# A change to a kernel

A Trainium2 kernel in raw Bass. Each change is traced through the code before it is run; then its result is given, and at the end why.

## The inputs

From the reference program:

~~~python
kernel_name = 'mk_vit_tower_cls_d1_tok_img1024_r4_01a92c'
~~~

The reference program's inputs, by name, type and shape:

~~~text
x: float32 [16, 96, 96, 3]
cls_tok: float32 [1, 1, 256]
L0_tok_W_proj: float32 [256, 768]
L0_tok_b_proj: float32 [256]
L0_tok_pos_emb: float32 [36, 256]
L0_attn_Wq: float32 [256, 256]
L0_attn_Wk: float32 [256, 256]
L0_attn_Wv: float32 [256, 256]
L0_attn_Wo: float32 [256, 256]
L0_attn_bo: float32 [256]
L0_attn_betas: float32 [1, 4, 1, 1]
L0_attn_mem: float32 [4, 64, 64]
L0_attn_z: float32 [4, 64, 1]
L0_ffn_ln_gamma: float32 [256]
L0_ffn_ln_beta: float32 [256]
L0_ffn_router_w: float32 [8, 256]
L0_ffn_w12: float32 [8, 2048, 256]
L0_ffn_w3: float32 [8, 256, 1024]
~~~

## The kernel

This version passes the check below. Parts that the changes do not touch are left out, as marked.

~~~python
from contextlib import ExitStack
import numpy as np
import concourse.bass as bass
from concourse import mybir
F32 = mybir.dt.float32
F32R = mybir.dt.float32r
BF16 = mybir.dt.bfloat16
U32 = mybir.dt.uint32
ALU = mybir.AluOpType
ACT = mybir.ActivationFunctionType
AX_X = mybir.AxisListType.X
P = 128
D = 256
KD = D // P
IMAGES, SIDE, PATCH, CHANNELS = 16, 96, 16, 3
NPATCH = (SIDE // PATCH) ** 2
S = NPATCH + 1
T = IMAGES * S
KE = PATCH * PATCH * CHANNELS // P
IMG_PER_GROUP = P // S
G_ROWS = IMG_PER_GROUP * S
# ... lines 22 to 28 stand in the diff
CAP = -(-T * TOPK * 5 // (4 * EXPERTS))
NS = CAP
TILE_SLOTS = (P, NS - P)
LANES = (P, 48)
ROW = 288
TOP_AT, TOPI_AT, TOKEN_AT = D, D + 8, D + 16
AREA = 640
# ... lines 36 to 40 left out
MASKED = -3.0e38
def vit_tower(nc, xT, wpT, pos_cls, bias_rows, wqkvoT, bo, betas, mem_diag, z4, gamma, beta, routerT, w12T, w3T,
              c_mask, c_before, c_ident, c_token, c_head, c_expert, c_area, out):
    with ExitStack() as ctx:
        def sb(name, shape, dt=F32):
            return ctx.enter_context(nc.sbuf_tensor(name, shape, dt))
        def sem(name):
            return ctx.enter_context(nc.semaphore(name))
        bank = [ctx.enter_context(nc.psum_tensor(f"bank{i}", [P, 512], F32)) for i in range(8)]
# ... lines 50 to 52 left out
        ident = sb("ident", [P, P])
# ... lines 54 to 73 left out
        def sb1(name, shape, dt=F32):
            return dense.enter_context(nc.sbuf_tensor(name, shape, dt))
        pos = sb1("pos", [G_ROWS, D])
        bias = sb1("bias", [G_ROWS, D])
        ident_bf = sb1("ident_bf", [G_ROWS, G_ROWS], BF16)
        mask_bf = sb1("mask_bf", [G_ROWS, G_ROWS], BF16)
        mask = sb1("mask", [G_ROWS, G_ROWS])
        before = sb1("before", [G_ROWS, G_ROWS])
        x_flat = sb1("x_flat", [P, GROUPS * KE * G_ROWS])
        x_sb = x_flat[:, :].rearrange("p (g k c) -> p g k c", g=GROUPS, k=KE)
        x_taken = [0]
        def in_x_space(rows, a, b, c):
            start = x_taken[0]
            x_taken[0] += a * b * c
            return x_flat[0:rows, start:start + a * b * c].rearrange("p (a b c) -> p a b c", a=a, b=b)
        wp_sb = sb1("wp_sb", [P, KE, D])
        w_sb = sb1("w_sb", [P, 4, KD, D])
        bo_b = sb1("bo_b", [G_ROWS, D])
        area_row = sb1("area_row", [1, EXPERTS])
        token_info = sb1("token_info", [G_ROWS, GROUPS])
# ... lines 94 to 102 stand in the diff
        hn = sb1("hn", [G_ROWS, GROUPS, D])
        TP = GROUPS * G_ROWS
        WP, XG = KE * D, KE * G_ROWS
        wp_hi = sb1("wp_hi", [P, KE, D], F32R)
        wp_lo = sb1("wp_lo", [P, KE, D], F32R)
        x_hi, x_lo = ([sb1(f"x_{n}{b}", [P, KE, G_ROWS], F32R)[:, :, :] for b in range(2)] for n in ("hi", "lo"))
        w_hi = sb1("w_hi", [P, 3, KD, D], F32R)
        w_lo = sb1("w_lo", [P, 3, KD, D], F32R)
        hnT_lo = sb1("hnT_lo", [P, KD, TP], F32R)
        hnT_hi = sb1("hnT_hi", [P, KD, TP], F32R)
        v_sb = sb1("v_sb", [G_ROWS, GROUPS, D])
        qT = sb1("qT", [P, 2, T])
        kT = sb1("kT", [P, 2, T])
# ... lines 116 to 124 stand in the diff
        negmax = sb1("negmax", [G_ROWS, GROUPS, HEADS])
        psums = sb1("psums", [G_ROWS, GROUPS, HEADS])
        aoT = in_x_space(P, 2, 2, G_ROWS)
        xnT = in_x_space(P, 2, KD, G_ROWS)
# ... lines 129 to 141 left out
        yT = sb("yT", [P, KD, NS])
        w_slot = sb("w_slot", [P, EXPERTS, 2])
        slot_token = sb("slot_token", [P, EXPERTS, 2], U32)
        yw = [[sb(f"yw{b}_{s}", [P, D]) for s in range(2)] for b in range(2)]
# ... lines 146 to 152 stand in the diff
        x_lo_done = sem("x_lo_done")
        w_hi_done = sem("w_hi_done")
        w_lo_done = sem("w_lo_done")
        hnT_lo_done = sem("hnT_lo_done")
# ... lines 157 to 159 left out
        in_attn = sem("in_attn")
# ... lines 161 to 163 left out
        h_copied = sem("h_copied")
# ... lines 165 to 172 left out
        qk_in_psum = sem("qk_in_psum")
        q_done = sem("q_done")
        k_done = sem("k_done")
        qneg_done = sem("qneg_done")
        qexp_done = sem("qexp_done")
        sq_done = sem("sq_done")
        gate_exp = sem("gate_exp")
# ... lines 180 to 185 stand in the diff
        gate_in_psum = sem("gate_in_psum")
        memgate_done = sem("memgate_done")
        mem_done = sem("mem_done")
# ... lines 189 to 233 left out
        def cols(g):
            return slice(g * G_ROWS, g * G_ROWS + ROWS[g])
        WIDE = [(m, n) for n in range(2) for m in range(2)]
# ... lines 237 to 243 stand in the diff
        ROUTER_BANKS = (7, 7, 7, 3, 2, 0)
        block = ctx.enter_context(nc.Block())
        @block.sync
        def _(sp):
            for g in range(2):
# ... lines 249 to 260 stand in the diff
            sp.dma_start(z_sb[:, :, :], z4).then_inc(in_attn, 16)
            sp.dma_start(mem_bd[:, :, :], mem_diag).then_inc(in_attn, 16)
            sp.dma_start(head_rows[:, :, :], c_head).then_inc(in_attn, 16)
            sp.dma_start(gamma_t[:, :], gamma).then_inc(in_ffn, 16)
            sp.dma_start(beta_t[:, :], beta).then_inc(in_ffn, 16)
            sp.dma_start(router_sb[:, :, :], routerT).then_inc(in_ffn, 16)
            sp.dma_start(before[:, :], c_before).then_inc(in_ffn, 16)
            sp.dma_start(expert_iota[:, :], c_expert.partition_broadcast(G_ROWS)).then_inc(in_ffn, 16)
            sp.dma_start(expert_of[:, :], c_expert.partition_broadcast(P)).then_inc(in_ffn, 16)
            sp.dma_start(area_row[:, :], c_area).then_inc(in_ffn, 16)
            sp.dma_start(token_info[:, :], c_token).then_inc(in_ffn, 16)
            sp.wait_ge(rows_cleared, 1)
# ... lines 273 to 276 left out
            for b in range(2):
                sp.dma_start(w12[b][:, :], w12T[b]).then_inc(w12_in[b], 16)
                sp.dma_start(w3[b][:, :, :], w3T[b]).then_inc(w3_in[b], 16)
            for g in range(GROUPS):
                sp.wait_ge(h2_done, g + 1)
                sp.dma_start(out[g * G_ROWS:g * G_ROWS + ROWS[g], :], h2[0:ROWS[g], g, :]).then_inc(h2_stored, 16)
# ... lines 283 to 298 left out
        def _(pe):
            E_BANK, T_BANK, V_BANK = (0, 1), (2, 3), (4, 5)
            def embed(g):
# ... lines 302 to 307 left out
                for k in range(KE):
# ... lines 309 to 313 left out
                    mm = pe.matmul(o, x_lo[g % 2][:, k, :], wp_hi[:, k, :], start=False, stop=(k == KE - 1))
                mm.then_inc(embed_done, 1)
            def turn_hn(g):
# ... lines 317 to 322 left out
                for k in range(KD):
                    tr = pe.transpose(bank[T_BANK[g % 2]][:, k * P:k * P + R], hn[0:R, g, k * P:(k + 1) * P], ident[0:R, 0:R])
                tr.then_inc(hnT_in_psum, 1)
            def value(g):
                full = slice(g * G_ROWS, (g + 1) * G_ROWS)
                pe.wait_ge(hnT_done, g + 1)
                pe.wait_ge(hnT_lo_done, g + 1)
                if g == 0:
                    pe.wait_ge(w_hi_done, 1)
                    pe.wait_ge(w_lo_done, 1)
# ... lines 333 to 335 left out
                for k in range(KD):
                    pe.matmul(o, hnT_hi[:, k, full], w_hi[:, 2, k, :], start=(k == 0), stop=False)
                    pe.matmul(o, hnT_hi[:, k, full], w_lo[:, 2, k, :], start=False, stop=False)
                    mm = pe.matmul(o, hnT_lo[:, k, full], w_hi[:, 2, k, :], start=False, stop=(k == KD - 1))
                mm.then_inc(v_in_psum, 1)
            def keep_warm(passes):
                pe.wait_ge(in_wp[0], 16)
                for n in range(passes):
# ... lines 344 to 350 stand in the diff
                    pe.matmul(o, w_hi[:, which, k, rows], hnT_hi[:, k, half(hf)], start=(k == 0), stop=False)
                    pe.matmul(o, w_hi[:, which, k, rows], hnT_lo[:, k, half(hf)], start=False, stop=False)
                    mm = pe.matmul(o, w_lo[:, which, k, rows], hnT_hi[:, k, half(hf)], start=False, stop=(k == KD - 1))
                mm.then_inc(qk_in_psum, 1)
            keep_warm(2)
            for t in range(GROUPS + 3):
                if t < GROUPS:
                    embed(t)
                if t == GROUPS + 1:
                    pe.wait_ge(w_hi_done, 2)
                    pe.wait_ge(w_lo_done, 2)
                    for n in range(2):
# ... lines 363 to 397 stand in the diff
                pe.wait_ge(k_done, 2 if g == 0 else 4)
                if g >= 2:
                    pe.wait_ge(exp_done, g - 1)
                for hh in range(2):
                    pe.matmul(bank[S_BANK[g % 2][hh]][0:R, 0:2 * R].rearrange("p (h c) -> p h c", h=2), ident_bf[:, 0:R],
                              mask_bf[:, 0:R].unsqueeze(1).broadcast_to([G_ROWS, 2, R]), start=True, stop=False, skip_group_check=True)
                for hd in range(HEADS):
                    rows = slice(HD * (hd % 2), HD * (hd % 2) + HD)
                    mm = pe.matmul(bank[S_BANK[g % 2][hd % 2]][0:R, (hd // 2) * R:(hd // 2 + 1) * R], qT[rows, hd // 2, cols(g)],
                                   kT[rows, hd // 2, cols(g)], start=False, stop=True, skip_group_check=True)
                mm.then_inc(s_in_psum, 1)
            def turn_probs(g):
# ... lines 410 to 416 stand in the diff
                    tr = pe.transpose(bank[PT_BANK][0:R, hd * R:(hd + 1) * R], probs[0:R, g % 2, hd, 0:R], ident[0:R, 0:R])
                tr.then_inc(pT_in_psum, 1)
            def attend(g):
                R = ROWS[g]
                pe.wait_ge(pT_done, g + 1)
                if g == 0:
                    pe.wait_ge(memgate_done, 4)
                if g >= 1:
                    pe.wait_ge(ao_done, g)
                for hd in range(HEADS):
                    rows = slice(HD * (hd % 2), HD * (hd % 2) + HD)
                    mm = pe.matmul(bank[PV_BANK][rows, (hd // 2) * R:(hd // 2 + 1) * R],
                                   v_sb[0:R, g, hd * HD:(hd + 1) * HD], probsT[0:R, g % 2, hd, 0:R], start=True, stop=True)
                mm.then_inc(pv_done, 1)
# ... lines 431 to 433 left out
            def project(g):
                R = ROWS[g]
                if g == 0:
                    pe.wait_ge(mem_done, 4)
# ... lines 438 to 443 stand in the diff
                                   start=(k == 0), stop=(k == 1))
                mm.then_inc(wo_done, 1)
            def turn_xn(g):
                R = ROWS[g]
# ... lines 448 to 453 left out
                for k in range(KD):
                    tr = pe.transpose(bank[ROUTER_BANKS[g]][:, k * P:k * P + R], rowbuf[0:R, g, k * P:(k + 1) * P], ident[0:R, 0:R])
                tr.then_inc(xnT_in_psum, 1)
            def route(g):
                R = ROWS[g]
                pe.wait_ge(xnT_done, g + 1)
                for k in range(KD):
                    mm = pe.matmul(bank[ROUTER_BANKS[g]][0:R, 2 * P:2 * P + EXPERTS], xnT[:, g % 2, k, 0:R],
                                   router_sb[:, k, :], start=(k == 0), stop=(k == KD - 1))
                mm.then_inc(logits_in_psum, 1)
            def count(g):
                R = ROWS[g]
                o = bank[ROUTER_BANKS[g]][0:R, 2 * P + EXPERTS:2 * P + 2 * EXPERTS]
                pe.wait_ge(logits_read, g + 1)
                pe.matmul(o, ones_bf[0:1, 0:R], area_bf[:, :], start=True, stop=False)
                for past in range(g):
                    pe.matmul(o, ones_bf[:, 0:R], hot[:, past, :], start=False, stop=False)
# ... lines 471 to 481 stand in the diff
                    order = ((6, route), (3, turn_probs), (4, project), (6, count), (5, turn_xn), (0, score), (3, attend))
                else:
                    order = ((3, turn_probs), (4, project), (3, attend), (6, route), (5, turn_xn), (6, count))
                for lag, stage in order:
                    if 0 <= t - lag < GROUPS and not (stage == score and t - lag < 2):
# ... lines 487 to 492 stand in the diff
                pe.wait_ge(rows_back[e], 48)
                if e >= 1:
                    pe.wait_ge(xb_done, KD * e)
                for k in range(KD):
                    for s, n in enumerate(TILE_SLOTS):
                        tr = pe.transpose(bank[XB_BANK][:, k * D + s * P:k * D + s * P + n], rows_in[0:n, e, s, k * P:(k + 1) * P],
                                          ident[0:n, 0:n])
                tr.then_inc(xT_in_psum, 1)
            def gate_up(e, fc):
# ... lines 502 to 508 left out
                for part in range(2):
                    o = bank[GU_BANK[step % len(GU_BANK)]][:, part * NS:(part + 1) * NS]
                    for k in range(KD):
                        mm = pe.matmul(o, w[:, part, k, :], xb[b][:, k, :], start=(k == 0), stop=(k == KD - 1))
                mm.then_inc(gate_up_in_psum, 1)
            def down(e, fc):
# ... lines 515 to 520 left out
                for k in range(KD):
                    mm = pe.matmul(bank[YT_BANK[k]][:, 0:NS], w3[e % 2][:, fc, k * P:(k + 1) * P], hid[:, step % 4, :],
                                   start=(fc == 0), stop=(fc == FC - 1))
                    if step == STEPS - 1 and k == 0:
                        mm.then_inc(last_half, 1)
                mm.then_inc(down_done, 1)
            def turn_y(e):
# ... lines 528 to 530 left out
                for s, n in enumerate(TILE_SLOTS):
                    for k in range(KD):
                        tr = pe.transpose(bank[Y_BANK][0:n, s * D + k * P:s * D + (k + 1) * P], yT[:, k, s * P:s * P + n], ident[:, :])
                tr.then_inc(y_in_psum, 1)
            def turn_last_y():
# ... lines 536 to 539 left out
                for s, n in enumerate(TILE_SLOTS):
                    for k in range(KD):
                        tr = pe.transpose(bank[(Y_BANK, XB_BANK)[s]][0:n, k * P:(k + 1) * P], yT[:, k, s * P:s * P + n], ident[:, :])
                    tr.then_inc(y_in_psum, 1)
            def keep_busy(passes):
                pe.wait_ge(w12_in[0], 16)
# ... lines 546 to 552 stand in the diff
                    gate_up(e, fc)
                    if fc >= 2:
                        down(e, fc - 2)
                    elif e >= 1:
# ... lines 557 to 565 left out
        def _(act):
            for n, ks in enumerate(WP_HALVES):
                act.dma_start(wp_sb[:, ks, :], wpT[:, ks, :]).then_inc(in_wp[n], 16)
            act.dma_start(ident[:, :], c_ident).then_inc(in_ident, 16)
            def copy_hnT(g):
# ... lines 571 to 574 left out
                act.activation(hnT_hi[:, :, cols(g)], bank[2 + g % 2][:, 0:2 * P].rearrange("p (k c) -> p k c", k=KD)[:, :, 0:R],
                               ACT.Copy).then_inc(hnT_done, 1)
            def copy_v(g):
                R = ROWS[g]
                act.wait_ge(v_in_psum, g + 1)
                act.activation(v_sb[0:R, g, :], bank[4 + g % 2][0:R, 0:D], ACT.Copy).then_inc(v_done, 1)
            def split_x(g):
                act.wait_ge(in_x[g], 16)
                if g >= 2:
                    act.wait_ge(embed_done, g - 1)
                act.activation(x_hi[g % 2], x_sb[:, g, :, :], ACT.Copy).then_inc(x_hi_done, 1)
            def split_wp(n):
# ... lines 587 to 595 stand in the diff
            split_x(1)
            split_w(2)
            for t in range(GROUPS + 3):
                if t + 2 < GROUPS:
# ... lines 600 to 640 stand in the diff
                if t >= 2:
                    act.wait_ge(pT_in_psum, t - 1)
                for hd in range(HEADS):
                    a = act.activation(probs[0:R, t % 2, hd, 0:R], bank[S_BANK[t % 2][hd % 2]][0:R, (hd // 2) * R:(hd // 2 + 1) * R], ACT.Exp,
                                       bias=negmax[0:R, t, hd:hd + 1], accum_out=psums[0:R, t, hd:hd + 1])
                a.then_inc(exp_done, 1)
            def copy_probsT(g):
# ... lines 648 to 651 left out
                act.activation(probsT[0:R, g % 2, :, 0:R], bank[PT_BANK][0:R, 0:HEADS * R].rearrange("p (h c) -> p h c", h=HEADS),
                               ACT.Copy).then_inc(pT_done, 1)
            def copy_xnT(g):
# ... lines 655 to 660 left out
                for k in range(KD):
                    a = act.activation(xnT[:, g % 2, k, 0:R], bank[ROUTER_BANKS[g]][:, k * P:k * P + R], ACT.Identity,
                                       scale=gamma_t[:, k:k + 1], bias=beta_t[:, k:k + 1])
                a.then_inc(xnT_done, 1)
            def copy_gate(n):
# ... lines 666 to 682 stand in the diff
                for k in range(KD):
                    act.activation(xb[e % 2][:, k, :], bank[XB_BANK][:, k * D:k * D + NS], ACT.Identity,
                                   scale=gamma_t[:, k:k + 1], bias=beta_t[:, k:k + 1]).then_inc(xb_done, 1)
            def weigh():
                act.wait_ge(gap_done, 1)
                act.activation(e1[:, :, :], gap[:, :, :], ACT.Exp).then_inc(e1_done, 1)
# ... lines 689 to 694 left out
            def take_yT(e):
# ... lines 696 to 698 left out
                for k in range(KD):
                    act.activation(yT[:, k, :], bank[YT_BANK[k]][:, 0:NS], ACT.Copy).then_inc(yT_done, 1)
            def outputs(e):
                b = e % 2
                act.wait_ge(y_in_psum, e + 1)
                for s, n in enumerate(TILE_SLOTS):
# ... lines 705 to 709 left out
                    act.activation(yw[b][s][0:n, :], bank[Y_BANK][0:n, s * D:(s + 1) * D], ACT.Copy,
                                   scale=w_slot[0:n, e, s:s + 1]).then_inc(yw_done[s], 1)
# ... lines 712 to 727 left out
            act.activation(yT[:, 0, :], bank[YT_BANK[0]][:, 0:NS], ACT.Copy).then_inc(yT_done, 1)
            act.wait_ge(y_in_psum, e + 1)
            act.wait_ge(scattered[e % 2][0], 16 * (e // 2))
            act.activation(yw[e % 2][0][0:P, :], bank[Y_BANK][0:P, 0:D], ACT.Copy, scale=w_slot[0:P, e, 0:1]).then_inc(yw_done[0], 1)
        @block.vector
        def _(dve):
            steps = [0]
            def then(ins):
                steps[0] += 1
                ins.then_inc(dve_step, 1)
# ... lines 738 to 744 stand in the diff
            dve.memset(hnT_lo[:, :, T:TP].bitcast(F32), 0.0)
            dve.memset(hnT_hi[:, :, T:TP].bitcast(F32), 0.0).then_inc(hnT_pad, 1)
            dve.memset(rows_in[:, :, :, :], 0.0).then_inc(rows_cleared, 1)
            def norm1(g):
                R = ROWS[g]
                dve.wait_ge(rstd1_done, g + 1)
                dve.tensor_scalar(hn[0:R, g, :], h[0:R, g, :], mv1[0:R, g, 0:1], rstd1[0:R, g:g + 1],
                                  ALU.subtract, ALU.mult).then_inc(hn_done, 1)
            def split_x(g):
                dve.wait_ge(x_hi_done, g + 1)
                dve.tensor_tensor(x_lo[g % 2], x_sb[:, g, :, :], x_hi[g % 2].bitcast(F32), ALU.subtract).then_inc(x_lo_done, 1)
            def split_hnT(g):
                R = ROWS[g]
                dve.wait_ge(hnT_done, g + 1)
                dve.tensor_tensor(hnT_lo[:, :, cols(g)], bank[2 + g % 2][:, 0:2 * P].rearrange("p (k c) -> p k c", k=KD)[:, :, 0:R],
                                  hnT_hi[:, :, cols(g)].bitcast(F32), ALU.subtract).then_inc(hnT_lo_done, 1)
            def split_wp(n):
                ks = WP_HALVES[n]
                dve.wait_ge(wp_hi_done, n + 1)
                dve.tensor_tensor(wp_lo[:, ks, :], wp_sb[:, ks, :], wp_hi[:, ks, :].bitcast(F32),
                                  ALU.subtract).then_inc(wp_lo_done, 1)
            def split_w(n):
                which = (2, 0, 1)[n]
                dve.wait_ge(w_hi_done, n + 1)
                dve.tensor_tensor(w_lo[:, which, :, :], w_sb[:, which, :, :], w_hi[:, which, :, :].bitcast(F32),
                                  ALU.subtract).then_inc(w_lo_done, 1)
# ... lines 771 to 776 left out
            for g in range(GROUPS):
# ... lines 778 to 781 left out
                dve.tensor_tensor(h[0:R, g, :], bank[g % 2][0:R, 0:D], pos[0:R, :], ALU.add).then_inc(h_copied, 1)
                dve.wait_ge(h_copied, g + 1)
                then(dve.bn_stats(stats[0:R, g, :], h[0:R, g, :]))
                then(dve.bn_aggr(mv1[0:R, g, :], stats[0:R, g, :]))
                dve.tensor_scalar(var1[0:R, g:g + 1], mv1[0:R, g, 1:2], EPS, None, ALU.add).then_inc(var1_done, 1)
                if g + 2 < GROUPS:
                    split_x(g + 2)
                if g in (0, 3, 4):
                    split_w((0, 3, 4).index(g))
                if g >= 2:
# ... lines 792 to 798 stand in the diff
            dve.wait_ge(in_ffn, 128)
            dve.wait_ge(rowbuf_set, 1)
            dve.tensor_copy(rowbuf[0:G_ROWS, :, TOKEN_AT], token_info[:, :])
            dve.tensor_copy(before_bf[:, :], before[:, :])
            dve.tensor_copy(area_bf[:, :], area_row[:, :])
            dve.wait_ge(gate_exp, 1)
            then(dve.tensor_scalar(gate[:, :], gate[:, :], 1.0, None, ALU.add))
            then(dve.reciprocal(gate[:, :], gate[:, :]))
# ... lines 807 to 819 stand in the diff
                for hh in range(2):
                    max_ins = dve.tensor_reduce(negmax[0:R, g, hh::2], bank[S_BANK[g % 2][hh]][0:R, 0:2 * R].rearrange("p (h c) -> p h c", h=2),
                                                AX_X, ALU.max)
# ... lines 823 to 836 stand in the diff
                then(dve.reciprocal(psums[0:R, g, :], psums[0:R, g, :]))
                then(dve.tensor_tensor(psums[0:R, g, :], psums[0:R, g, :], keep[0:R, :], ALU.mult))
                dve.tensor_tensor(probs[0:R, g % 2, :, 0:R], probs[0:R, g % 2, :, 0:R],
                                  psums[0:R, g, :].unsqueeze(2).broadcast_to([R, HEADS, R]), ALU.mult).then_inc(pn_done, 1)
            def add_memory(g):
                R = ROWS[g]
                dve.wait_ge(pv_done, g + 1)
                if g == 0:
                    dve.wait_ge(mem_done, 4)
                if g >= 2:
                    dve.wait_ge(wo_done, g - 1)
                dve.tensor_tensor(aoT[:, g % 2, :, 0:R], bank[PV_BANK][:, 0:2 * R].rearrange("p (m c) -> p m c", m=2),
                                  memT[:, :, cols(g)], ALU.add).then_inc(ao_done, 1)
            def residual(g):
                R = ROWS[g]
                dve.wait_ge(wo_done, g + 1)
                dve.tensor_tensor(h2[0:R, g, :], bank[WO_BANK][0:R, 0:D], h[0:R, g, :], ALU.add).then_inc(h2_done, 1)
# ... lines 854 to 856 left out
                dve.tensor_scalar(var2[0:R, g:g + 1], mv2[0:R, g, 1:2], 1.0 + EPS, EPS * EPS, ALU.mult, ALU.add).then_inc(var2_done, 1)
            def norm2(g):
                R = ROWS[g]
                dve.wait_ge(rstd2_done, g + 1)
                dve.tensor_scalar(rowbuf[0:R, g, 0:D], h2[0:R, g, :], mv2[0:R, g, 0:1], rstd2[0:R, g:g + 1],
                                  ALU.subtract, ALU.mult).then_inc(xn_done, 1)
            def rank(g):
# ... lines 864 to 872 left out
                then(dve.tensor_tensor(hots[0:R, :, :], expert_iota[0:R, :].unsqueeze(1).broadcast_to([R, 2, EXPERTS]),
                                       top_i[:, 0:2].unsqueeze(2).broadcast_to([R, 2, EXPERTS]), ALU.is_equal))
                dve.tensor_tensor(hot[0:R, g, :], hots[0:R, 0, :], hots[0:R, 1, :], ALU.add).then_inc(hot_done, 1)
            def send(g):
                R = ROWS[g]
                dve.wait_ge(count_done, g + 1)
                then(dve.tensor_tensor(placed[0:R, :, :], hots[0:R, :, :],
                                       bank[ROUTER_BANKS[g]][0:R, 2 * P + EXPERTS:2 * P + 2 * EXPERTS].unsqueeze(1).broadcast_to([R, 2, EXPERTS]), ALU.mult))
# ... lines 881 to 895 stand in the diff
                    for n in (2 * t - 4, 2 * t - 3):
                        memory_part(n, *WIDE[n])
            for b in range(2):
# ... lines 899 to 901 left out
            def slots_before():
# ... lines 903 to 908 left out
                dve.tensor_tensor(gap[:, :, :], rows_in[:, :, :, TOP_AT + 1], rows_in[:, :, :, TOP_AT], ALU.subtract).then_inc(gap_done, 1)
            def slots_after():
# ... lines 911 to 915 left out
                dve.tensor_tensor(w_slot[:, :, :], w_slot[:, :, :], e1[:, :, :], ALU.mult).then_inc(slots_done, 1)
# ... lines 917 to 936 left out
            dve.tensor_scalar(yw[e % 2][1][0:n, :], bank[XB_BANK][0:n, 0:D], w_slot[0:n, e, 1:2], None, ALU.mult).then_inc(yw_done[1], 1)
        @block.gpsimd
        def _(pool):
            pool.memset(rowbuf[:, :, :], 0.0).then_inc(rowbuf_set, 1)
            pool.wait_ge(in_pos, 32)
            pool.tensor_tensor(pos[:, :], pos[:, :], bias[:, :], ALU.add).then_inc(pos_done, 1)
# ... lines 943 to 947 left out
            def send(g):
                n = -(-ROWS[g] // 16) * 16
                pool.wait_ge(dest_done, g + 1)
                if g == 0:
                    pool.wait_ge(area_cleared, 16)
                for k in range(TOPK):
# ... lines 954 to 966 stand in the diff
                if e == 0:
                    pool.wait_ge(slots_done, 1)
                pool.indirect_dma_start(out=out, out_offset=bass.IndirectOffsetOnAxis(ap=slot_token[0:n, e, s:s + 1], axis=0),
                                        in_=yw[b][s][0:n, :], in_offset=None, bounds_check=T - 1, oob_is_err=False,
                                        compute_op=ALU.add).then_inc(scattered[b][s], 16)
# ... lines 972 to 978 left out
def _constants():
    q = np.arange(G_ROWS)
    seen = (q[:, None] // S == q[None, :] // S) & (q[:, None] >= q[None, :])
    mask = np.where(seen, 0, MASKED).astype(np.float32)
# ... lines 983 to 992 stand in the diff
    import concourse.bacc as bacc
    from concourse.bass_utils import run_bass_kernel_spmd
    side = SIDE // PATCH
    def to_partitions(a, k):
        return a.reshape(k, P, -1).transpose(1, 0, 2)
    patches = np.asarray(x).reshape(IMAGES, side, PATCH, side, PATCH, CHANNELS).transpose(0, 1, 3, 2, 4, 5).reshape(IMAGES, NPATCH, -1)
    tokens = np.pad(patches, ((0, 0), (1, 0), (0, 0))).reshape(T, -1)
    tokens = np.pad(tokens, ((0, GROUPS * G_ROWS - T), (0, 0))).reshape(GROUPS, G_ROWS, KE, P)
# ... lines 1001 to 1006 left out
    for n in range(HEADS):
        rows = slice(n % 2 * HD, (n % 2 + 1) * HD)
# ... lines 1009 to 1011 left out
    arrays = [
        tokens.transpose(0, 3, 2, 1),
        to_partitions(np.asarray(L0_tok_W_proj).T, KE),
        np.tile(image_rows, (IMG_PER_GROUP, 1)),
        np.tile(bias_rows, (IMG_PER_GROUP, 1)),
        np.stack([to_partitions(w, KD) for w in weights], axis=1),
# ... lines 1018 to 1033 left out
~~~

## The check

Each version is built for the chip and then run in the instruction-level simulator with its race detector on. The run must end, and the outputs must be finite and agree with the reference within bounds. A version can fail by a data race, a semaphore race, a deadlock, NaN or inf, wrong values, a read of memory that it has not written, or a refusal by the build. The simulator fills memory that was never written with NaN and refuses most reads of bytes that still belong to an earlier tile. The race detector takes semaphore waits and drains, with what follows from them, as order. Queue order serves between TensorE's matmuls and transposes, except in the row-tile case below; on another engine it does not order a compute instruction's write after an earlier compute instruction's read, whatever the distance. It also counts as data races, when nothing orders them, two engines on one PSUM bank and 32-partition quadrant, reads included; two matmuls from different row tiles of one tiling mode into one bank and quadrant; and two Pool instructions in which different Q7 cores both read or both write the same 16 partitions, the cores being counted from each operand's start partition. A wait on an engine's compute instruction covers its earlier compute instructions. Most reads of SBUF or PSUM bytes last written under another tensor's name are refused, padding included.

## Change 1, to the kernel above

~~~diff
--- before.py
+++ after.py
@@ -22,7 +22,7 @@
 GROUPS = -(-T // G_ROWS)
 ROWS = [min(G_ROWS, T - g * G_ROWS) for g in range(GROUPS)]
 HEADS, HD = 4, 64
-HALF = T // 2
+HALF = GROUPS // 2 * G_ROWS + 1
 EXPERTS, TOPK = 8, 2
 F = 1024
 FC = F // P
@@ -94,9 +94,8 @@
         router_sb = sb1("router_sb", [P, KD, EXPERTS])
         mem_bd = sb1("mem_bd", [P, 2, P])
         z_sb = sb1("z_sb", [P, 2, HEADS])
-        head_rows = sb1("head_rows", [HEADS, 2, P])
-        head_rows_r = sb1("head_rows_r", [HEADS, 2, P], F32R)
-        eps_den = sb1("eps_den", [HEADS, 1])
+        head_rows = sb1("head_rows", [2 * HEADS, 2, P])
+        head_rows_r = sb1("head_rows_r", [2 * HEADS, 2, P], F32R)
         gate = sb1("gate", [P, HEADS])
         keep = sb1("keep", [G_ROWS, HEADS])
         h = sb1("h", [G_ROWS, GROUPS, D])
@@ -116,9 +115,9 @@
         qneg = sb1("qneg", [P, 2, T])
         sqT = sb1("sqT", [P, 2, T])
         memT = qneg
-        denT = in_x_space(HEADS, 1, 1, T)[:, 0, 0]
-        denT_hi = sb1("denT_hi", [HEADS, T], F32R)
-        denT_lo = sb1("denT_lo", [HEADS, T], F32R)
+        den = sb1("den", [G_ROWS, GROUPS, HEADS])
+        den_split = sb1("den_split", [G_ROWS, GROUPS, 2, HEADS], F32R)
+        denT = sb1("denT", [2 * HEADS, T], F32R)
         memgate = in_x_space(P, 1, 2, HALF)[:, 0]
         probs = in_x_space(G_ROWS, 2, HEADS, G_ROWS)
         probsT = in_x_space(G_ROWS, 2, HEADS, G_ROWS)
@@ -146,7 +145,7 @@
         in_wp = [sem(f"in_wp{n}") for n in range(2)]
         in_x = [sem(f"in_x{g}") for g in range(GROUPS)]
         in_ident = sem("in_ident")
-        in_w = sem("in_w")
+        in_w = [sem(f"in_w{n}") for n in range(3)]
         wp_hi_done = sem("wp_hi_done")
         wp_lo_done = sem("wp_lo_done")
         x_hi_done = sem("x_hi_done")
@@ -180,6 +179,8 @@
         gate_done = sem("gate_done")
         den_in_psum = sem("den_in_psum")
         den_done = sem("den_done")
+        denT_in_psum = sem("denT_in_psum")
+        denT_done = sem("denT_done")
         den_read = sem("den_read")
         mem_gated = sem("mem_gated")
         mem_in_psum = sem("mem_in_psum")
@@ -237,7 +238,11 @@
         QK_BANK = (6, 7, 0, 1)
         WP_HALVES = (slice(0, KE // 2), slice(KE // 2, KE))
         def half(n):
-            return slice(n * HALF, (n + 1) * HALF)
+            return (slice(0, HALF), slice(HALF, T))[n]
+        WIDTH = (HALF, T - HALF)
+        MEM_HALF = (slice(0, HALF - 2), slice(HALF - 2, T))
+        DEN_HALF = (slice(0, GROUPS // 2 * G_ROWS), slice(GROUPS // 2 * G_ROWS, T))
+        HALF_GROUPS = (range(0, GROUPS // 2), range(GROUPS // 2, GROUPS))
         S_BANK = ((2, 3), (0, 1))
         PT_BANK = 4
         PV_BANK, WO_BANK = 5, 6
@@ -249,12 +254,14 @@
                 sp.dma_start(x_sb[:, g, :, :], xT[g]).then_inc(in_x[g], 16)
             sp.dma_start(pos[:, :], pos_cls).then_inc(in_pos, 16)
             sp.dma_start(bias[:, :], bias_rows).then_inc(in_pos, 16)
-            sp.wait_ge(in_x[0], 16)
-            sp.dma_start(x_sb[:, 2, :, :], xT[2]).then_inc(in_x[2], 16)
-            sp.dma_start(w_sb[:, :, :, :], wqkvoT).then_inc(in_w, 16)
-            sp.wait_ge(in_x[1], 16)
-            for g in range(3, GROUPS):
+            for g in range(2, GROUPS):
+                sp.wait_ge(in_x[g - 2], 16)
                 sp.dma_start(x_sb[:, g, :, :], xT[g]).then_inc(in_x[g], 16)
+                if g == 3:
+                    sp.dma_start(w_sb[:, 2, :, :], wqkvoT[:, 2, :, :]).then_inc(in_w[0], 16)
+                if g == 4:
+                    sp.dma_start(w_sb[:, 0:2, :, :], wqkvoT[:, 0:2, :, :]).then_inc(in_w[1], 16)
+            sp.dma_start(w_sb[:, 3, :, :], wqkvoT[:, 3, :, :]).then_inc(in_w[2], 16)
             sp.dma_start(mask[:, :], c_mask).then_inc(in_attn, 16)
             sp.dma_start(bo_b[:, :], bo.partition_broadcast(G_ROWS)).then_inc(in_attn, 16)
             sp.dma_start(gate[:, :], betas.partition_broadcast(P)).then_inc(in_attn, 16)
@@ -344,7 +351,7 @@
                     pe.matmul(bank[7][:, :], wp_sb[:, 0, 0:P], wp_sb[:, 0:2, :].rearrange("p k d -> p (k d)"), start=True, stop=True)
             def project_in(which, n):
                 m, hf = WIDE[n]
-                o, rows = bank[QK_BANK[n]][:, 0:HALF], slice(m * P, (m + 1) * P)
+                o, rows = bank[QK_BANK[n]][:, 0:WIDTH[hf]], slice(m * P, (m + 1) * P)
                 if which == 1:
                     pe.wait_ge(q_done, n + 1)
                 for k in range(KD):
@@ -363,35 +370,43 @@
                         project_in(0, n)
                 if 2 <= t <= GROUPS + 1:
                     turn_hn(t - 2)
+                if t == GROUPS + 2:
+                    pe.wait_ge(w_hi_done, 3)
+                    pe.wait_ge(w_lo_done, 3)
+                    for n in range(2):
+                        project_in(1, n)
                 if t >= 3:
                     value(t - 3)
-            pe.wait_ge(h_copied, GROUPS)
-            for n in range(2, len(WIDE)):
-                project_in(0, n)
-            pe.wait_ge(w_hi_done, 3)
-            pe.wait_ge(w_lo_done, 3)
-            for n in range(len(WIDE)):
-                project_in(1, n)
             def memory_den(hf):
                 pe.wait_ge(v_done, GROUPS)
                 pe.wait_ge(sq_done, 2 * hf + 2)
                 if hf == 1:
                     pe.wait_ge(den_read, 1)
-                for m in range(2):
-                    mm = pe.matmul(bank[PT_BANK][0:HEADS, 0:HALF], z_sb[:, m, :], sqT[:, m, half(hf)], start=(m == 0), stop=(m == 1))
+                for g in HALF_GROUPS[hf]:
+                    for m in range(2):
+                        mm = pe.matmul(bank[PT_BANK][0:ROWS[g], g * HEADS:(g + 1) * HEADS], sqT[:, m, cols(g)], z_sb[:, m, :],
+                                       start=(m == 0), stop=(m == 1))
                 mm.then_inc(den_in_psum, 1)
+            def turn_den(hf):
+                pe.wait_ge(den_done, hf + 1)
+                for n, g in enumerate(HALF_GROUPS[hf]):
+                    R = ROWS[g]
+                    tr = pe.transpose(bank[(PV_BANK, PT_BANK)[hf]][0:2 * HEADS, n * G_ROWS:n * G_ROWS + R],
+                                      den_split[0:R, g, :, :].bitcast(F32).rearrange("p s h -> p (s h)"), ident[0:R, 0:R])
+                tr.then_inc(denT_in_psum, 1)
             def memory(n):
                 m, hf = WIDE[n]
-                pe.wait_ge(den_done, hf + 1)
+                tokens = MEM_HALF[hf]
+                W = tokens.stop - tokens.start
+                pe.wait_ge(denT_done, hf + 1)
                 if n == 0:
                     pe.wait_ge(mem_gated, 1)
                 if n >= 1:
                     pe.wait_ge(memgate_done, n)
                 if n >= 2:
                     pe.wait_ge(mem_done, n - 1)
-                pe.matmul(bank[PV_BANK][:, 0:HALF], head_rows_r[:, m, :], denT_hi[:, half(hf)], start=True, stop=False)
-                pe.matmul(bank[PV_BANK][:, 0:HALF], head_rows_r[:, m, :], denT_lo[:, half(hf)], start=False, stop=True).then_inc(gate_in_psum, 1)
-                pe.matmul(bank[6 + n % 2][:, 0:HALF], mem_bd[:, m, :], sqT[:, m, half(hf)],
+                pe.matmul(bank[PV_BANK][:, 0:W], head_rows_r[:, m, :], denT[:, tokens], start=True, stop=True).then_inc(gate_in_psum, 1)
+                pe.matmul(bank[6 + n % 2][:, 0:W], mem_bd[:, m, :], sqT[:, m, tokens],
                           start=True, stop=True).then_inc(mem_in_psum, 1)
             def score(g):
                 R = ROWS[g]
@@ -410,7 +425,7 @@
                 R = ROWS[g]
                 pe.wait_ge(pn_done, g + 1)
                 if g == 0:
-                    pe.wait_ge(den_read, 2)
+                    pe.wait_ge(denT_done, 2)
                 if g >= 1:
                     pe.wait_ge(pT_done, g)
                 for hd in range(HEADS):
@@ -438,6 +453,8 @@
                 if g >= 1:
                     pe.wait_ge(h2_done, g)
                 pass_time(bank[WO_BANK][:, D:2 * D], 1)
+                if g == 0:
+                    pe.wait_ge(in_w[2], 16)
                 pe.wait_ge(ao_done, g + 1)
                 for k in range(2):
                     mm = pe.matmul(bank[WO_BANK][0:R, 0:D], aoT[:, g % 2, k, 0:R], w_sb[:, 3, k, :],
@@ -471,11 +488,18 @@
                 pe.wait_ge(hot_done, g + 1)
                 pe.matmul(o, before_bf[0:R, 0:R], hot[0:R, g, :], start=False, stop=True).then_inc(count_done, 1)
             memory_den(0)
+            pe.wait_ge(h_copied, GROUPS)
+            for n in range(2, len(WIDE)):
+                project_in(0, n)
+            for n in range(2, len(WIDE)):
+                project_in(1, n)
+            turn_den(0)
             pe.wait_ge(mask_set, 1)
             score(0)
             memory_den(1)
             score(1)
             memory(0)
+            turn_den(1)
             memory(1)
             for t in range(GROUPS + 6):
                 if t < GROUPS + 2:
@@ -487,6 +511,7 @@
                         stage(t - lag)
                     if t == 3 and stage == turn_probs:
                         memory(2)
+                    if t == 3 and stage == score:
                         memory(3)
             GU_BANK, YT_BANK, XB_BANK, Y_BANK = (0, 1, 2, 7), (3, 4), 5, 6
             def turn_x(e):
@@ -546,7 +571,7 @@
                 pe.wait_ge(h2_done, GROUPS)
                 for n in range(passes):
                     pe.matmul(bank[Y_BANK][:, :], w12[0][:, 0:P], w12[0][:, 0:512], start=True, stop=True)
-            keep_busy(5)
+            keep_busy(7)
             turn_x(0)
             for e in range(EXPERTS):
                 for fc in range(FC):
@@ -587,9 +612,20 @@
                 act.wait_ge(in_wp[n], 16)
                 act.activation(wp_hi[:, WP_HALVES[n], :], wp_sb[:, WP_HALVES[n], :], ACT.Copy).then_inc(wp_hi_done, 1)
             def split_w(which):
-                if which == 2:
-                    act.wait_ge(in_w, 16)
+                act.wait_ge(in_w[0 if which == 2 else 1], 16)
                 act.activation(w_hi[:, which, :, :], w_sb[:, which, :, :], ACT.Copy).then_inc(w_hi_done, 1)
+            def copy_q(n):
+                m, hf = WIDE[n]
+                act.wait_ge(qk_in_psum, n + 1)
+                act.activation(qT[:, m, half(hf)], bank[QK_BANK[n]][:, 0:WIDTH[hf]], ACT.Copy).then_inc(q_done, 1)
+            def exp_q(n):
+                m, hf = WIDE[n]
+                act.wait_ge(qneg_done, n + 1)
+                act.activation(qneg[:, m, half(hf)], qneg[:, m, half(hf)], ACT.Exp).then_inc(qexp_done, 1)
+            def copy_k(n):
+                m, hf = WIDE[n]
+                act.wait_ge(qk_in_psum, 4 + n + 1)
+                act.activation(kT[:, m, half(hf)], bank[QK_BANK[n]][:, 0:WIDTH[hf]], ACT.Copy).then_inc(k_done, 1)
             split_wp(0)
             split_x(0)
             split_wp(1)
@@ -600,41 +636,31 @@
                     split_x(t + 2)
                 if t in (1, 2):
                     split_w(t - 1)
+                if t == GROUPS:
+                    act.wait_ge(in_attn, 96)
+                    act.activation(gate[:, :], gate[:, :], ACT.Exp, scale=-1.0).then_inc(gate_exp, 1)
+                if t == GROUPS + 1:
+                    copy_q(0)
+                    copy_q(1)
                 if 2 <= t <= GROUPS + 1:
                     copy_hnT(t - 2)
+                if t == GROUPS + 2:
+                    exp_q(0)
+                    exp_q(1)
+                    copy_k(0)
+                    copy_k(1)
                 if t >= 3:
                     copy_v(t - 3)
-            act.wait_ge(in_attn, 96)
-            act.activation(gate[:, :], gate[:, :], ACT.Exp, scale=-1.0).then_inc(gate_exp, 1)
-            def copy_q(n):
-                m, hf = WIDE[n]
-                act.wait_ge(qk_in_psum, n + 1)
-                act.activation(qT[:, m, half(hf)], bank[QK_BANK[n]][:, 0:HALF], ACT.Copy).then_inc(q_done, 1)
-            def exp_q(n):
-                m, hf = WIDE[n]
-                act.wait_ge(qneg_done, n + 1)
-                act.activation(qneg[:, m, half(hf)], qneg[:, m, half(hf)], ACT.Exp).then_inc(qexp_done, 1)
-            def copy_k(n):
-                m, hf = WIDE[n]
-                act.wait_ge(qk_in_psum, 4 + n + 1)
-                act.activation(kT[:, m, half(hf)], bank[QK_BANK[n]][:, 0:HALF], ACT.Copy).then_inc(k_done, 1)
-            def read_den(hf):
-                act.wait_ge(den_in_psum, hf + 1)
-                act.activation(denT[:, half(hf)], bank[PT_BANK][0:HEADS, 0:HALF], ACT.Identity, bias=eps_den[:, :]).then_inc(den_read, 1)
-            copy_q(0)
-            copy_q(1)
-            exp_q(0)
-            exp_q(1)
+            def turn_copy(hf):
+                act.wait_ge(denT_in_psum, hf + 1)
+                act.activation(denT[:, DEN_HALF[hf]], bank[(PV_BANK, PT_BANK)[hf]][0:2 * HEADS, 0:DEN_HALF[hf].stop - DEN_HALF[hf].start], ACT.Copy).then_inc(denT_done, 1)
             copy_q(2)
             copy_q(3)
-            copy_k(0)
+            copy_k(2)
             exp_q(2)
-            copy_k(1)
             exp_q(3)
-            copy_k(2)
             copy_k(3)
-            read_den(0)
-            read_den(1)
+            turn_copy(0)
             def softmax(t):
                 R = ROWS[t]
                 act.wait_ge(max_done, t + 1)
@@ -666,17 +692,21 @@
                 act.wait_ge(gate_in_psum, n + 1)
                 if n >= 2:
                     act.wait_ge(mem_done, n - 1)
-                act.activation(memgate[:, n % 2, :], bank[PV_BANK][:, 0:HALF], ACT.Copy).then_inc(memgate_done, 1)
+                tokens = MEM_HALF[WIDE[n][1]]
+                W = tokens.stop - tokens.start
+                act.activation(memgate[:, n % 2, 0:W], bank[PV_BANK][:, 0:W], ACT.Copy).then_inc(memgate_done, 1)
             softmax(0)
             copy_gate(0)
+            turn_copy(1)
             copy_gate(1)
             for t in range(GROUPS + 7):
                 for lag, stage in ((1, softmax), (5, copy_xnT), (2, copy_probsT)):
                     if 0 <= t - lag < GROUPS and not (stage == softmax and t - lag < 1):
                         stage(t - lag)
-                if t == 2:
-                    copy_gate(2)
-                    copy_gate(3)
+                    if t == 2 and stage == copy_probsT:
+                        copy_gate(2)
+                    if t == 3 and stage == softmax:
+                        copy_gate(3)
             GU_BANK, YT_BANK, XB_BANK, Y_BANK = (0, 1, 2, 7), (3, 4), 5, 6
             def take_tokens(e):
                 act.wait_ge(xT_in_psum, e + 1)
@@ -738,7 +768,7 @@
                 dve.wait_ge(dve_step, steps[0])
             dve.memset(minus_half[:, :], -0.5).then_inc(consts_set, 1)
             dve.memset(ones_bf[:, :], 1.0)
-            dve.memset(eps_den[:, :], 1e-6)
+            dve.memset(den[:, :, :], 1.0)
             dve.memset(dest[:, :, :], EXPERTS * AREA)
             dve.memset(logits[:, :, :], 0.0)
             dve.memset(hot[:, :, :], 0.0)
@@ -792,7 +822,24 @@
                     split_hnT(g - 2)
                 norm1(g)
             split_hnT(GROUPS - 2)
+            def q_min(n):
+                m, hf = WIDE[n]
+                dve.wait_ge(q_done, n + 1)
+                dve.tensor_scalar(qneg[:, m, half(hf)], qT[:, m, half(hf)], 0.0, None, ALU.min).then_inc(qneg_done, 1)
+            def feature(n):
+                m, hf = WIDE[n]
+                dve.wait_ge(qexp_done, n + 1)
+                dve.scalar_tensor_tensor(out=sqT[:, m, half(hf)], in0=qT[:, m, half(hf)], scalar=0.0,
+                                         in1=qneg[:, m, half(hf)], op0=ALU.max, op1=ALU.add).then_inc(sq_done, 1)
+            dve.wait_ge(in_attn, 96)
+            full = GROUPS - 1
+            dve.tensor_tensor(h[0:G_ROWS, 0:full, :], h[0:G_ROWS, 0:full, :], bo_b[:, :].unsqueeze(1).broadcast_to([G_ROWS, full, D]), ALU.add)
+            then(dve.tensor_tensor(h[0:ROWS[full], full, :], h[0:ROWS[full], full, :], bo_b[0:ROWS[full], :], ALU.add))
+            q_min(0)
+            q_min(1)
             split_hnT(GROUPS - 1)
+            feature(0)
+            feature(1)
             dve.wait_ge(in_attn, 96)
             dve.tensor_copy(head_rows_r[:, :, :], head_rows[:, :, :])
             dve.tensor_copy(mask_bf[:, :], mask[:, :]).then_inc(mask_set, 1)
@@ -807,13 +854,6 @@
             dve.tensor_scalar(keep[:, :], gate[0:G_ROWS, :], -1.0, 1.0, ALU.mult, ALU.add)
             mem_heads = mem_bd[:, :, :].rearrange("p m (h c) -> p (m h) c", h=2)
             dve.tensor_tensor(mem_heads, mem_heads, gate[:, :].unsqueeze(2).broadcast_to([P, HEADS, HD]), ALU.mult).then_inc(mem_gated, 1)
-            for n, (m, hf) in enumerate(WIDE):
-                dve.wait_ge(q_done, n + 1)
-                dve.tensor_scalar(qneg[:, m, half(hf)], qT[:, m, half(hf)], 0.0, None, ALU.min).then_inc(qneg_done, 1)
-            for n, (m, hf) in enumerate(WIDE):
-                dve.wait_ge(qexp_done, n + 1)
-                dve.scalar_tensor_tensor(out=sqT[:, m, half(hf)], in0=qT[:, m, half(hf)], scalar=0.0,
-                                         in1=qneg[:, m, half(hf)], op0=ALU.max, op1=ALU.add).then_inc(sq_done, 1)
             def row_max(g):
                 R = ROWS[g]
                 dve.wait_ge(s_in_psum, g + 1)
@@ -823,14 +863,25 @@
                 then(max_ins)
                 dve.tensor_scalar(negmax[0:R, g, :], negmax[0:R, g, :], -1.0, None, ALU.mult).then_inc(max_done, 1)
             def invert_den(hf):
+                groups = HALF_GROUPS[hf]
+                lo, hi = groups[0], groups[-1] + 1
+                even = hi if ROWS[hi - 1] == G_ROWS else hi - 1
+                dve.wait_ge(den_in_psum, hf + 1)
+                ins = dve.tensor_scalar(den[:, lo:even, :], bank[PT_BANK][0:G_ROWS, lo * HEADS:even * HEADS].rearrange("p (g h) -> p g h", h=HEADS),
+                                        1e-6, None, ALU.add)
+                if even < hi:
+                    ins = dve.tensor_scalar(den[0:ROWS[even], even, :], bank[PT_BANK][0:ROWS[even], even * HEADS:hi * HEADS], 1e-6, None, ALU.add)
+                ins.then_inc(den_read, 1)
                 dve.wait_ge(den_read, hf + 1)
-                then(dve.reciprocal(denT[:, half(hf)], denT[:, half(hf)]))
-                then(dve.tensor_copy(denT_hi[:, half(hf)], denT[:, half(hf)]))
-                dve.tensor_tensor(denT_lo[:, half(hf)], denT[:, half(hf)], denT_hi[:, half(hf)].bitcast(F32), ALU.subtract).then_inc(den_done, 1)
+                then(dve.reciprocal(den[:, lo:hi, :], den[:, lo:hi, :]))
+                then(dve.tensor_copy(den_split[:, lo:hi, 0, :], den[:, lo:hi, :]))
+                dve.tensor_tensor(den_split[:, lo:hi, 1, :], den[:, lo:hi, :], den_split[:, lo:hi, 0, :].bitcast(F32), ALU.subtract).then_inc(den_done, 1)
             def memory_part(n, m, hf):
                 dve.wait_ge(memgate_done, n + 1)
                 dve.wait_ge(mem_in_psum, n + 1)
-                dve.tensor_tensor(memT[:, m, half(hf)], bank[6 + n % 2][:, 0:HALF], memgate[:, n % 2, :], ALU.mult).then_inc(mem_done, 1)
+                tokens = MEM_HALF[hf]
+                W = tokens.stop - tokens.start
+                dve.tensor_tensor(memT[:, m, tokens], bank[6 + n % 2][:, 0:W], memgate[:, n % 2, 0:W], ALU.mult).then_inc(mem_done, 1)
             def normalise(g):
                 R = ROWS[g]
                 dve.wait_ge(exp_done, g + 1)
@@ -881,15 +932,22 @@
                 with nc.allow_low_precision(reason="whole row numbers, one of them not zero"):
                     dve.tensor_reduce(dest[0:R, g, :], placed[0:R, :, :], AX_X, ALU.add).then_inc(dest_done, 1)
             GU_BANK, YT_BANK, XB_BANK = (0, 1, 2, 7), (3, 4), 5
-            full = GROUPS - 1
-            dve.tensor_tensor(h[0:G_ROWS, 0:full, :], h[0:G_ROWS, 0:full, :], bo_b[:, :].unsqueeze(1).broadcast_to([G_ROWS, full, D]), ALU.add)
-            then(dve.tensor_tensor(h[0:ROWS[full], full, :], h[0:ROWS[full], full, :], bo_b[0:ROWS[full], :], ALU.add))
             invert_den(0)
+            q_min(2)
+            q_min(3)
+            feature(2)
+            feature(3)
             row_max(0)
+            invert_den(1)
             row_max(1)
-            invert_den(1)
-            for t in range(GROUPS + 7):
-                for lag, stage in ((5, residual), (4, add_memory), (1, row_max), (6, rank), (5, norm2), (6, send), (2, normalise)):
+            for t in range(GROUPS + 6):
+                if t < GROUPS + 2:
+                    order = ((5, residual), (4, add_memory), (1, row_max), (6, rank), (5, norm2), (6, send), (2, normalise))
+                elif t == GROUPS + 2:
+                    order = ((5, residual), (4, add_memory), (4, residual), (3, add_memory), (5, norm2), (6, rank), (6, send))
+                else:
+                    order = ((5, norm2), (4, residual), (6, rank), (6, send))
+                for lag, stage in order:
                     if 0 <= t - lag < GROUPS and not (stage == row_max and t - lag < 2):
                         stage(t - lag)
                 if t in (2, 3):
@@ -954,13 +1012,13 @@
                     pool.indirect_dma_start(out=rows_dram, out_offset=bass.IndirectOffsetOnAxis(ap=dest[0:n, g, k:k + 1], axis=0),
                                             in_=rowbuf[0:n, g, :], in_offset=None, bounds_check=EXPERTS * AREA - 1,
                                             oob_is_err=False).then_inc(rows_sent, 16)
-            for t in range(GROUPS + 1):
+            for t in range(GROUPS + 3):
                 if t < GROUPS:
                     R = ROWS[t]
                     pool.wait_ge(var2_done, t + 1)
                     pool.tensor_tensor(rstd2[0:R, t:t + 1], var2[0:R, t:t + 1], minus_half[0:R, :], ALU.pow).then_inc(rstd2_done, 1)
-                if t >= 1:
-                    send(t - 1)
+                if t >= 3:
+                    send(t - 3)
             def scatter(e, s):
                 b, n = e % 2, SCATTER_ROWS[s]
                 pool.wait_ge(yw_done[s], e + 1)
@@ -983,10 +1041,10 @@
     before = (q[:, None] < q[None, :]).astype(np.float32)
     expert = np.arange(EXPERTS, dtype=np.float32)
     token = (np.minimum(q[:, None] + G_ROWS * np.arange(GROUPS)[None, :], T) - FAR).astype(np.float32)
-    head = np.zeros((HEADS, 2, P), np.float32)
+    head = np.zeros((2, HEADS, 2, P), np.float32)
     for n in range(HEADS):
-        head[n, n // 2, n % 2 * HD:(n % 2 + 1) * HD] = 1
-    return [mask, before, np.eye(P, dtype=np.float32), token, head, expert, AREA * expert[None, :]]
+        head[:, n, n // 2, n % 2 * HD:(n % 2 + 1) * HD] = 1
+    return [mask, before, np.eye(P, dtype=np.float32), token, head.reshape(2 * HEADS, 2, P), expert, AREA * expert[None, :]]
 def kernel(x, cls_tok, L0_tok_W_proj, L0_tok_b_proj, L0_tok_pos_emb, L0_attn_Wq, L0_attn_Wk, L0_attn_Wv, L0_attn_Wo,
            L0_attn_bo, L0_attn_betas, L0_attn_mem, L0_attn_z, L0_ffn_ln_gamma, L0_ffn_ln_beta, L0_ffn_router_w,
            L0_ffn_w12, L0_ffn_w3):
~~~

### Trace

1. The diff, hunk by hunk.
- HALF: T = 592, G_ROWS = 111, GROUPS = 6, ROWS = five of 111 and one of 37. HALF goes from 296 to 334.
- head_rows and head_rows_r grow to 8 partitions; eps_den goes.
- den, den_split and denT replace the old denT, denT_hi and denT_lo.
- in_w becomes three semaphores; denT_in_psum and denT_done are new.
- half(), WIDTH (334, 258), MEM_HALF (0:332, 332:592), DEN_HALF (0:333, 333:592), HALF_GROUPS.
- SP: w_sb loaded in three parts, x waits changed.
- PE: project_in(1, 0..1) moves into the t loop at t = 8; project_in(0, 2..3) and project_in(1, 2..3) move after memory_den(0); memory_den is per group, turn_den is new, memory has one gate matmul.
- PE: wait changes in turn_probs and project; memory(3) moves; keep_busy(7).
- ACT: copy_q, exp_q and copy_k move into the loop; turn_copy replaces read_den; copy_gate placement changes.
- DVE: den memset, q_min/feature split and moved, bo added earlier, invert_den reads bank 4, new stage order.
- Pool: send lags by 3. Constants: head doubled.

2. HALF and column coverage. half(0) = 0:334 reaches column 333, in group 3. Is group 3 of hnT ready for project_in(0, 0) at t = 7? value(3) ran at t = 6 and waited `hnT_done` 4 and `hnT_lo_done` 4, on the same queue. Covered. MEM_HALF[0] needs denT 0:332, inside DEN_HALF[0]. MEM_HALF[1] needs column 332 from the first half, and denT_done 2 covers both. One bank holds 512 fp32; the widest output is 334.

3. head and den layout. den_split[0:R, g] flattens to (s h), 8 columns, so its transpose puts hi on partitions 0-3 and lo on 4-7. `head.reshape(2 * HEADS, 2, P)` repeats the four head rows, so one matmul adds hi and lo. den is memset to 1.0, so rows 37:111 of group 5 are defined before the reciprocal of den[:, 3:6, :]. Values agree.

4. Space. Removed per partition: denT_hi and denT_lo, 2 × 2368 B, and eps_den. Added: den 96 B, den_split 192 B, denT 2368 B. That shrinks. In x_flat, of 6·6·111 = 3996 elements, memgate grows by 76 while the old denT's 592 leave.

5. SP parts. split_w(2) waits in_w[0], split_w(0) and split_w(1) wait in_w[1], project(0) waits in_w[2]. Each part has its own semaphore, so the full 16 means that part has landed, as the Trainium skill's DMA page states. No wait on an earlier consumer closes a cycle here: in_x[g - 2] is incremented by a DMA issued earlier.

6. qk_in_psum: who counts, and in what order? `mm.then_inc(qk_in_psum, 1)` ends every project_in, for q and k alike. The waits are fixed numbers: copy_q(n) waits `n + 1`, copy_k(n) waits `4 + n + 1`. Those numbers assume four q projections before the first k projection. The new PE order is:
- t = 7: project_in(0, 0) makes 1, project_in(0, 1) makes 2.
- t = 8: project_in(1, 0) makes 3, project_in(1, 1) makes 4.
- after memory_den(0): project_in(0, 2) makes 5, project_in(0, 3) makes 6, project_in(1, 2) makes 7, project_in(1, 3) makes 8.
So copy_k(0), whose data is ready at 4 at the latest, waits for 5, which only project_in(0, 2) supplies.

7. Does PE reach project_in(0, 2) while ACT stands at copy_k(0)? ACT at t = 8 runs, in order, exp_q(0), exp_q(1), copy_k(0), copy_k(1), then `copy_v(t - 3)` = copy_v(5). Up to t = 7 it has done copy_v(0) to copy_v(4), so v_done = 5. PE at t = 8 does the k projections and value(5), leaves the loop and reaches `memory_den(0)`. Its first line is `pe.wait_ge(v_done, GROUPS)`, that is 6. The sixth increment is copy_v(5), behind copy_k(0) on ACT.

8. Could another path free either side? All increments of v_done printed come from copy_v on ACT, one per group; all increments of qk_in_psum come from project_in on PE. ACT waits in its stream and so does PE; each engine runs its own instruction stream, and the Trainium skill describes ScalarE's queue as strict FIFO, so copy_v(5) cannot overtake the blocked copy_k(0). On PE the partial reorder window only pulls weight loads ahead; matmuls start and complete in program order. The next statements on PE, `pe.wait_ge(h_copied, GROUPS)` and project_in(0, 2), lie behind memory_den(0).

9. Is the point reached, rather than an earlier stop? copy_q(0) and copy_q(1) at ACT t = 7 wait 1 and 2, supplied by PE at t = 7 before turn_hn(5). project_in(0, ·) needs w_lo_done 2, from DVE's g = 3 pass. q_min(0), q_min(1) need q_done 1 and 2 and stand before split_hnT(5); that needs hnT_done 6 from copy_hnT(5) on ACT, after copy_q(1). exp_q gets qneg_done from q_min. project_in(1, 0) needs q_done 1 and w_lo_done 3 (DVE g = 4). All satisfied, so ACT comes to copy_k(0) and PE to memory_den(0).

10. The same numbering has a second consequence: copy_q(2) waits 3, which project_in(1, 0) would satisfy, so bank 0 could be read before project_in(0, 2) wrote it. Execution does not get that far.

11. Remaining places. invert_den(1) stands after row_max(0) on DVE, while PE issues score(0) before memory_den(1); no cycle there. turn_den(1) writes bank 4 after den_done 2, which follows the DVE read. turn_copy(1) stands between copy_gate(0) and copy_gate(1), and memory(1) needs denT_done 2 and memgate_done 1, both ahead. Pool's send loop to t = 8 still covers groups 0..5.

12. Weighing. The layout and arithmetic of the new denominator path hold up. The ring is certain on any schedule: ACT at copy_k(0) needs qk_in_psum 5, PE at memory_den(0) needs v_done 6, and each supplier stands behind the other's wait. The forecast is a deadlock with qk_in_psum at 4 and v_done at 5, met before the possible early read by copy_q(2).

Verdict before the run: it deadlocks (chance of passing: 4 in 100).

### Result

The version deadlocked.

~~~text
DeadlockException: Deadlock detected!
simulate(): machine quiescent with 34 timeline(s) still parked — deadlock:
  core 0 I-1406: parked on SemWait { wait: SyncWait { sync_type: semaphore, id: 135, ant_name: Some("qk_in_psum"), wait_mode: sem_ge_imm, wait_value: Some(5), wait_reg: None }, receive_overhead_ns: 8 }
  core 0 I-1931: parked on SemWait { wait: SyncWait { sync_type: semaphore, id: 143, ant_name: Some("den_in_psum"), wait_mode: sem_ge_imm, wait_value: Some(1), wait_reg: None }, receive_overhead_ns: 7 }
[cut]
~~~

## Trying a fix

Steps 6 to 8 found it: I-1406 waits for `qk_in_psum` 5, the number of `copy_k(0)`; I-1931, parked on `den_in_psum` 1, lies downstream. The message is cut. Both copies need counts in projection order, the early `copy_q(2)` of step 10 included. Separately, `norm1(5)` needs ordering before the bias write.

~~~diff
--- before.py
+++ after.py
@@ -617,5 +617,5 @@
             def copy_q(n):
                 m, hf = WIDE[n]
-                act.wait_ge(qk_in_psum, n + 1)
+                act.wait_ge(qk_in_psum, n + 1 + 2 * hf)
                 act.activation(qT[:, m, half(hf)], bank[QK_BANK[n]][:, 0:WIDTH[hf]], ACT.Copy).then_inc(q_done, 1)
             def exp_q(n):
@@ -625,5 +625,5 @@
             def copy_k(n):
                 m, hf = WIDE[n]
-                act.wait_ge(qk_in_psum, 4 + n + 1)
+                act.wait_ge(qk_in_psum, n + 3 + 2 * hf)
                 act.activation(kT[:, m, half(hf)], bank[QK_BANK[n]][:, 0:WIDTH[hf]], ACT.Copy).then_inc(k_done, 1)
             split_wp(0)
@@ -835,4 +835,5 @@
             full = GROUPS - 1
             dve.tensor_tensor(h[0:G_ROWS, 0:full, :], h[0:G_ROWS, 0:full, :], bo_b[:, :].unsqueeze(1).broadcast_to([G_ROWS, full, D]), ALU.add)
+            dve.wait_ge(hn_done, GROUPS)
             then(dve.tensor_tensor(h[0:ROWS[full], full, :], h[0:ROWS[full], full, :], bo_b[0:ROWS[full], :], ALU.add))
             q_min(0)
~~~

The q copies now wait for 1, 2, 5, 6 and the k copies for 3, 4, 7, 8, which matches the PE order. `copy_v(5)` then releases `memory_den(0)`. The wait for `hn_done` 6 orders the last read by `norm1` before the moved bias add writes group 5 of `h`; its supplier is already issued, so it closes no cycle. The remaining risk is a fault in the reordered later stages or in left-out lines. Chance of passing: 81 in 100.

The patched version passed the check.

The run confirms that the renumbered waits remove the deadlock; the patched version was not run on a chip. They cure it and keep the new PE order. `dve.wait_ge(hn_done, GROUPS)` adds a separate order: on DVE queue order does not order the bias write of group 5 after the read in `norm1(5)`, and the `hnT_done` 5 awaited in between belongs to group 4. No run shows a race between these two; the opening lines of `turn_hn` and `copy_hnT`, on which the argument also rests, are left out. "the early `copy_q(2)`" could not occur before the patch: `copy_k(1)` ahead of it waited for 6, past count 5.

## Why change 1 failed

Before the change PE issued all four q projections and then the four k projections, so `n + 1` and `4 + n + 1` named the right positions. A chip would hang too, since each engine runs its own instruction stream and synchronises only by semaphores (not run).

The trace in hindsight. The forecast was right. Steps 6 and 7 decided it. Two steps are false in part, neither on the ring. Step 11 gives a wrong count: `memory(1)` has hf = 0, so it waits for `denT_done` 1, not 2. The result settles that ACT reaches `copy_k(0)`, as step 9 argued; the PE end of the ring is not in the printed part of the message. Step 10's early read, repeated in step 12, cannot happen in the failing version: `copy_q(2)` waits only for 3, but on ACT it stands after `copy_k(1)`, which waits for 6, and `project_in(0, 2)` is count 5. The patched version lowers the wait of `copy_k(1)` to 4, and so it needs the 5 that it gives `copy_q(2)`. Step 9 leans partly on the left-out opening lines of `embed` and `turn_hn`. No step looks at the moved bias write of group 5 after the read in `norm1(5)`.

To carry over. When producers that share one counting semaphore are reordered, check every consumer's wait against the new issue order, raise each count that is below its producer's new position, and check that no wait needs a count whose producer stands behind another engine's wait on that consumer's later work.
